# A change to a kernel

A Trainium2 kernel in Tile. Each change is traced through the code before it is run; then its result is given, and at the end why.

## The inputs

The reference program's inputs, by name, type and shape:

~~~text
x: float32 [1250, 512]
src: int32 [21250]
dst: int32 [21250]
edge_attr_64: float32 [21250, 64]
L0_gnn_Wq: float32 [512, 2048]
L0_gnn_bq: float32 [2048]
L0_gnn_Wk: float32 [512, 2048]
L0_gnn_bk: float32 [2048]
L0_gnn_Wv: float32 [512, 2048]
L0_gnn_bv: float32 [2048]
L0_gnn_Wskip: float32 [512, 2048]
L0_gnn_bskip: float32 [2048]
L0_gnn_Wlin: float32 [2048, 512]
L0_gnn_blin: float32 [512]
L0_gnn_gamma: float32 [512]
L0_gnn_beta: float32 [512]
L0_ffn_gate_w: float32 [4, 512]
L0_ffn_thr_w: float32 [1, 512]
L0_ffn_fc1_w: float32 [4, 512, 512]
L0_ffn_lora_A: float32 [4, 512, 16]
L0_ffn_lora_B: float32 [4, 16, 512]
L0_ffn_fc2_w: float32 [4, 512, 512]
L1_gnn_u: float32 [1, 16]
L1_gnn_W1: float32 [576, 1024]
L1_gnn_b1: float32 [1024]
L1_gnn_W2: float32 [1024, 512]
L1_gnn_b2: float32 [512]
L1_ffn_Wq: float32 [512, 512]
L1_ffn_bq: float32 [512]
L1_ffn_Wk: float32 [512, 512]
L1_ffn_bk: float32 [512]
L1_ffn_Wv: float32 [512, 512]
L1_ffn_bv: float32 [512]
L1_ffn_Wo: float32 [512, 512]
L1_ffn_bo: float32 [512]
L1_ffn_g1: float32 [512]
L1_ffn_beta1: float32 [512]
L1_ffn_g2: float32 [512]
L1_ffn_beta2: float32 [512]
L1_ffn_Wg: float32 [512, 8]
L1_ffn_bg: float32 [8]
L1_ffn_W1: float32 [8, 512, 256]
L1_ffn_b1: float32 [8, 256]
L1_ffn_W2: float32 [8, 256, 512]
L1_ffn_b2: float32 [8, 512]
~~~

## The kernel

This version passes the check below. Parts that the changes do not touch are left out, as marked.

~~~python
import math
from contextlib import ExitStack
import concourse.bass as bass
import concourse.tile as tile
from concourse import mybir
from concourse._compat import with_exitstack
from concourse.bass import ds
from concourse.masks import make_identity
F32 = mybir.dt.float32
F16 = mybir.dt.float16
I32 = mybir.dt.int32
AF = mybir.ActivationFunctionType
OP = mybir.AluOpType
AX = mybir.AxisListType
PSUM = bass.MemoryType.PSUM
DRAM = bass.MemoryType.DRAM
P = 128
N = 1250
D = 512
NB = 10
NP = NB * P
LAST = N - (NB - 1) * P
E = 21250
EA = 64
EP, EC = 125, 170
WR = 16
NW = NP // WR
WC = 3
WP = 112
WE = WC * WP
ER = -(-(WE + 31) // 32)
NG = NW // 2
AWIN = [8 * WE // P] * 9 + [-(-7 * WE // P)]
# ... lines 34 to 36 left out
EPS = 1e-5
SA = 4.0
SW = 32.0
SP = 4096.0
NSL = [(0, 417), (417, 417), (834, 416)]
def rows_of(b):
    return LAST if b == NB - 1 else P
class Ctx:
    pass
@with_exitstack
def body(ctx: ExitStack, tc: tile.TileContext, A, out, dbg=None):
    nc = tc.nc
    dbg = dbg or {}
    g = Ctx()
    consts = ctx.enter_context(tc.tile_pool(name="consts", bufs=1))
    dram = ctx.enter_context(tc.tile_pool(name="dram", bufs=1, space=DRAM))
    psum_es = ctx.enter_context(ExitStack())
    psum = psum_es.enter_context(tc.tile_pool(name="psum", bufs=2, space=PSUM))
    small = ctx.enter_context(tc.tile_pool(name="small", bufs=4))
    def bank(tag, name):
        return psum.tile([P, 512], F32, name=name, tag=tag, bufs=2)
    def split(hi, lo, src, scale):
        first = nc.scalar.activation(hi, src, AF.Copy, scale=float(scale))
        nc.vector.scalar_tensor_tensor(lo, src, float(scale), hi, op0=OP.mult, op1=OP.subtract)
        return first
    chains = {}
    def chain(key, ins):
        if key in chains:
            tc.add_manual_dep(ins.ins, chains[key].ins.name, mybir.DependencyInfo(
                mybir.DependencyClass.NoSync, mybir.DependencyReason.DATA), reason=key)
        chains[key] = ins
        return ins
    def split_bias(hi, lo, src, bias):
        nc.scalar.activation(hi, src, AF.Identity, bias=bias)
        nc.vector.scalar_tensor_tensor(lo, src, bias, hi, op0=OP.add, op1=OP.subtract)
    def split_relu(hi, lo, src):
        nc.scalar.activation(hi, src, AF.Relu)
        nc.vector.scalar_tensor_tensor(lo, src, 0.0, hi, op0=OP.max, op1=OP.subtract)
    def mm3(ps, lh, ll, rh, rl, start, stop):
        nc.tensor.matmul(ps, lh, rh, start=start, stop=False)
        nc.tensor.matmul(ps, lh, rl, start=False, stop=False)
        nc.tensor.matmul(ps, ll, rh, start=False, stop=stop)
    minus_half = consts.tile([P, 1], F32)
    nc.vector.memset(minus_half, -0.5)
    def ln_stats(src, eps, tag, n=P):
        st = small.tile([P, 6], F32, name="st", tag=tag + "st")
        nc.vector.bn_stats(st[:n], src)
        mv = small.tile([P, 2], F32, name="mv", tag=tag + "mv")
        nc.vector.bn_aggr(mv[:n], st[:n])
        ve = small.tile([P, 1], F32, name="ve", tag=tag + "ve")
        nc.vector.tensor_scalar(ve[:n], mv[:n, 1:2], float(eps), None, op0=OP.add)
        rs = small.tile([P, 1], F32, name="rs", tag=tag + "rs")
        nc.gpsimd.tensor_tensor(rs[:n], ve[:n], minus_half[:n], op=OP.pow)
        return mv[:n, 0:1], rs[:n]
    def layernorm(dst, src, eps, tag, n=P):
        mu, rs = ln_stats(src, eps, tag, n)
        nc.vector.tensor_scalar(dst, src, mu, rs, op0=OP.subtract, op1=OP.mult)
    def norm_affine(dst, src, gamma, add, eps, tag, n=P):
        mu, rs = ln_stats(src, eps, tag, n)
        nc.vector.scalar_tensor_tensor(dst, src, mu, gamma, op0=OP.subtract, op1=OP.mult)
        nc.vector.scalar_tensor_tensor(dst, dst, rs, add, op0=OP.mult, op1=OP.add)
    def row_bcast(pool, name, src, n):
        t = pool.tile([P, n], F32, name=name)
        nc.sync.dma_start(t, bass.AP(tensor=src.tensor, offset=src.offset, ap=[[0, P], [1, n]]))
        return t
    ident = consts.tile([P, P], F16)
    make_identity(nc, ident)
    onesf = consts.tile([P, 1], F32)
    nc.vector.memset(onesf, 1.0)
    xr = dram.tile([NP, 2 * D], F16, name="xr")
    ud = dram.tile([NP, 4], F32, name="ud")
    Ls = dram.tile([NP, N], F32, name="Ls")
    Gs = dram.tile([NP, 2 * EA + 1], F32, name="Gs")
    skd = dram.tile([NP, D], F32, name="skd")
    xbd = dram.tile([NP, D], F32, name="xbd")
    xad = dram.tile([NP, D], F32, name="xad")
    ghd = dram.tile([NP, P], F16, name="ghd")
# ... lines 114 to 128 stand in the diff
        nc.vector.tensor_copy(thc, thi[:, 1, 0:1])
        df = cp.tile([EP, EC + 1], F16, name="df")
# ... lines 131 to 140 stand in the diff
        hot = cp.tile([EP, NW], F16, name="hot")
# ... lines 142 to 163 stand in the diff
        nc.vector.scalar_tensor_tensor(st[:, :NW], pw[0:1, :NW], float(EC), ge, op0=OP.mult, op1=OP.subtract)
        nc.vector.tensor_scalar(st[:, :NW], st[:, :NW], 0.0, None, op0=OP.max)
        nc.vector.memset(st[:, NW:], float(E))
        over = cp.tile([1, NW], F32, name="over")
        nc.vector.tensor_tensor(over, st[:, 1:], st[:, :NW], op=OP.subtract)
        nc.vector.tensor_scalar(over, over, float(WE), None, op0=OP.is_gt)
# ... lines 170 to 179 stand in the diff
            nc.vector.tensor_scalar(ix[:, j:j + 1], ix[:, 0:1], j, None, op0=OP.add)
        wi = cp.tile([NW, ER, 32, 2], I32, name="wi")
# ... lines 182 to 187 stand in the diff
            nc.vector.tensor_scalar(bit[:, q:q + 1], stc, 16 >> q, 4 - q, op0=OP.bitwise_and, op1=OP.arith_shift_right)
        nc.vector.tensor_copy(on[:, 0], bit)
        nc.vector.tensor_scalar(on[:, 1], bit, -1.0, 1.0, op0=OP.mult, op1=OP.add)
        n = ER * 32
        cur, nxt, keep = (cp.tile([NW, 2, n], F16, name=m) for m in ("wcur", "wnxt", "wkeep"))
        nc.vector.tensor_copy(cur, wi.rearrange("w r e k -> w k (r e)"))
        for q in range(5):
            m, sh = n - (16 >> q), 16 >> q
            nc.vector.tensor_scalar(keep[:, :, :m], cur[:, :, :m], on[:, 1, q:q + 1], None, op0=OP.mult)
# ... lines 197 to 222 stand in the diff
            c = Ctx()
            c.IDX = one.tile([WP, WC, NW], I32, name="IDX")
            c.sta = one.tile([1, NB], I32, name="sta")
            c.badi = one.tile([1, 1], I32, name="badi")
            c.G = G
            c.W = [one.tile([P, 2, 4, D], F16, name=f"W{h}") for h in range(4)]
            c.sk = one.tile([P, 2, 4, D], F16, name="sk")
            c.TB = one.tile([P, 4, 4], F32, name="TB")
            c.brs = one.tile([4, 2, D], F16, name="brs")
            c.u = one.tile([P, 2, 4, 4], F16, name="u")
# ... lines 233 to 273 stand in the diff
                    nc.vector.tensor_copy(x.brl[:, :, 2 * v + k:2 * v + k + 1], bh[:, k, 2 + v, :, None])
            onesq = one.tile([P, P], F32, name="onesq")
            nc.vector.memset(onesq, 1.0)
            bb = one.tile([P, 4, 4], F32, name="bb")
            bs = one.tile([P, 4], F32, name="bs")
            nc.vector.tensor_tensor(bb.rearrange("p a b -> p (a b)"), bc[:, 0], bc[:, 1], op=OP.mult)
            nc.vector.tensor_reduce(bs, bb, axis=AX.X, op=OP.add)
# ... lines 281 to 392 stand in the diff
        nc.vector.reciprocal(cn, cn)
        sel = tmp.tile([P, 4], F16, name="sel")
        nc.vector.memset(sel, 1.0)
        for k in range(2):
            nc.vector.tensor_scalar(sel[:, k:k + 1], gsrc[:, 2 * EA:], 1.0, None, op0=OP.min)
        bb = slice(b * P, (b + 1) * P)
        nc.vector.tensor_tensor(gsrc[:, :EA], gsrc[:, :EA], gsrc[:, EA:2 * EA], op=OP.add)
        gh = tmp.tile([P, P], F16, name="gh")
        nc.scalar.activation(gh[:, :EA], gsrc[:, :EA], AF.Copy, scale=cn)
        nc.vector.scalar_tensor_tensor(gh[:, EA:], gsrc[:, :EA], cn, gh[:, :EA], op0=OP.mult, op1=OP.subtract)
        nc.sync.dma_start(ghd[bb, :], gh)
        return sel
    def turn_sel(tmp, sel):
        pt = psum.tile([4, P], F16, name="pt", tag="t")
        nc.tensor.transpose(pt, sel, ident)
        sT = tmp.tile([4, P], F16, name="sT")
        nc.vector.tensor_copy(sT, pt)
        return sT
    def biases(ps, sT, brs):
        nc.tensor.matmul(ps, sT, brs[:, 0], start=False, stop=False)
        nc.tensor.matmul(ps, sT, brs[:, 1], start=False, stop=True)
    EPA = EPS * (SA * SW) ** 2
    def sparse(es, x):
        G, W, TB, IDX = x.G, x.W, x.TB, x.IDX
        one = es.enter_context(tc.tile_pool(name="s1", bufs=1))
        s = Ctx()
        rid = one.tile([P, NG], F32, name="rid")
        U = one.tile([P, NG], F32, name="U")
        ph = one.tile([P, 2, WC, P], F16, name="sph")
        PTT = [one.tile([P, 2, WC, P], F16, name=f"ptt{i}") for i in range(2)]
        DB = [one.tile([P, WE], F16, name=f"db{i}") for i in range(3)]
        pe = one.tile([P, WE], F32, name="spe")
        XT = [one.tile([P, 2, WC, 8, WP], F16, name=f"xt{i}") for i in range(2)]
        TT = [one.tile([P, 2, 4, 8, WR, 4], F16, name="TT0")]
        xts = s.xts = [one.tile([P, 8, P], F16, name=f"xts{i}") for i in range(3)]
        XG = []
        def more(es):
            xp = es.enter_context(tc.tile_pool(name="sx", bufs=1))
            XG.extend(xp.tile([P, 2, WC, 2 * D], F16, name=f"xg{i}") for i in range(3))
            x.big = XG[:2]
        def tables():
            rid_i = one.tile([P, NG], I32, name="rid_i")
            pi = one.tile([P, 1], I32, name="pi")
            nc.gpsimd.iota(pi, pattern=[[1, 1]], base=0, channel_multiplier=1)
            pd = one.tile([P, 2], I32, name="pd")
            nc.vector.tensor_scalar(pd[:, 0:1], pi, 60, 2, op0=OP.bitwise_and, op1=OP.arith_shift_right)
            nc.vector.tensor_scalar(pd[:, 1:2], pi, 64, 2, op0=OP.bitwise_and, op1=OP.arith_shift_right)
            pdf = one.tile([P, 2], F32, name="pdf")
            nc.vector.tensor_copy(pdf, pd)
            nc.gpsimd.iota(rid_i, pattern=[[32, NG]], base=0, channel_multiplier=0)
            nc.vector.tensor_copy(rid, rid_i)
            nc.vector.tensor_scalar(rid, rid, pdf[:, 0:1], pdf[:, 1:2], op0=OP.add, op1=OP.add)
            uv = ud.rearrange("(g w d) h -> w (d h) g", w=2, d=WR)
            for w in range(2):
                nc.sync.dma_start(U[w * 64:w * 64 + 64], uv[w])
            nc.vector.memset(ph[:, :, :, WP:], 0.0)
        def load_dst(b, slot=None):
            nc.sync.dma_start_transpose(xts[b % 3 if slot is None else slot], xr[b * P:(b + 1) * P, :])
        def fetch_dst(g):
            nc.sync.dma_start(DB[g % 3], dwd[2 * g:2 * g + 2][:, None, :].to_broadcast([2, 64, WE]))
        def gather(g):
            for w in range(2):
                for c in range(WC):
                    q = 2 * g + w
                    nc.gpsimd.indirect_dma_start(out=XG[g % 4][:WP, w, c], out_offset=None, in_=xr[:, :],
                                                 in_offset=bass.IndirectOffsetOnAxis(ap=IDX[:, c, q:q + 1], axis=0))
        def turn(g):
            nc.sync.dma_start_transpose(XT[g % 2].rearrange("p w c k e -> p (w c k) e"), XG[g % 4][:WP].rearrange("p w c n -> p (w c n)"))
        def tnext(q):
            b, k = divmod(q, 4)
            if b >= NB:
                return
            xt, t = xts[b % 3], TT[b % 2]
            ps = bank("t", "pT")
            for m in range(4):
                h, j = divmod(4 * k + m, 4)
                for c in range(4):
                    mm3(ps[:, m * P:(m + 1) * P], G[h][:, 0, c, j * P:(j + 1) * P], G[h][:, 1, c, j * P:(j + 1) * P],
                        xt[:, c], xt[:, 4 + c], c == 0, c == 3)
            for m in range(4):
                h, j = divmod(4 * k + m, 4)
                src = ps[:, m * P:(m + 1) * P].rearrange("p (w d) -> p w d", d=WR)
                split_bias(t[:, 0, j, :, :, h], t[:, 1, j, :, :, h], src, TB[:, h, j:j + 1])
        def soft(g):
            t = TT[g // 4 % 2]
            ps = bank("S", "pS")
            for j in range(4):
                for a, k in ((0, 0), (0, 4), (1, 0)):
                    for w in range(2):
                        q = 2 * (g % 4) + w
                        nc.tensor.matmul(ps[w * 64:w * 64 + 64, :WE], t[:, a, j, q].rearrange("p d h -> p (d h)"),
                                         XT[g % 2][:, w, :, k + j], start=j == 0 and a == 0 and k == 0,
                                         stop=j == 3 and a == 1)
            nc.vector.tensor_scalar(pe, DB[g % 3], rid[:, g:g + 1], -BIG, op0=OP.not_equal, op1=OP.mult)
            mx = small.tile([P, 1], F32, name="mx")
            nc.vector.tensor_tensor_reduce(pe, ps[:, :WE], pe, op0=OP.add, op1=OP.max, scale=1.0, scalar=-BIG, accum_out=mx)
            nm = small.tile([P, 1], F32, name="nm")
            nc.vector.tensor_scalar(nm, mx, -SC, 1e20, op0=OP.mult, op1=OP.min)
            eb = small.tile([P, 1], F32, name="eb")
            uu = U[:, g:g + 1]
            nc.vector.tensor_scalar(eb, nm, uu, uu, op0=OP.subtract, op1=OP.add)
            den = small.tile([P, 1], F32, name="den")
            nc.scalar.activation(pe, pe, AF.Exp, bias=eb, scale=SC, accum_out=den)
            rc = small.tile([P, 1], F32, name="rc")
            nc.vector.tensor_scalar(den, den, 1e-30, 1.0 / SP, op0=OP.max, op1=OP.mult)
            nc.vector.reciprocal(rc, den)
            p2 = ph
            pv = pe.rearrange("p (c e) -> p c e", c=WC)
            nc.scalar.activation(p2[:, 0, :, :WP], pv, AF.Copy, scale=rc)
            nc.vector.scalar_tensor_tensor(p2[:, 1, :, :WP], pv, rc, p2[:, 0, :, :WP], op0=OP.mult, op1=OP.subtract)
        def turn_p(g):
            nc.sync.dma_start_transpose(PTT[g % 2].rearrange("p a c n -> p (a c) n"), ph.rearrange("p a c n -> p (a c n)"))
        def loop():
            with ExitStack() as es:
                one = es.enter_context(tc.tile_pool(name="l1", bufs=1))
                two = es.enter_context(tc.tile_pool(name="l2", bufs=2))
                es.enter_context(tc.manual_schedule())
                XG.append(one.tile([P, 2, WC, 2 * D], F16, name="xg3"))
                TT.append(one.tile([P, 2, 4, 8, WR, 4], F16, name="TT1"))
                ZT = [one.tile([P, 8, 4, P], F16, name=f"ZT{i}") for i in range(2)]
                ZR, PO, FIN, OUT = {}, {}, {}, {}
                gam = row_bcast(one, "gam", A["L0_gnn_gamma"], D)
                def zgroup(g):
                    pt = PTT[g % 2]
                    ps = bank("z", "pz")
                    for c in range(WC):
                        for a, k in ((0, 0), (0, 1), (1, 0)):
                            for w in range(2):
                                ww = slice(w * 64, w * 64 + 64)
                                nc.tensor.matmul(ps[ww], pt[:WP, a, c, ww], XG[g % 4][:WP, w, c, k * D:(k + 1) * D],
# ... lines 523 to 527 left out
                def skip(b, i):
                    if i == 0:
                        PO[b] = bank("fo", "po")
                    xt = xts[b % 3]
                    mm3(PO[b], xt[:, i], xt[:, 4 + i], x.sk[:, 0, i], x.sk[:, 1, i], i == 0, False)
# ... lines 533 to 552 left out
                at = one.tile([P, AC, 2 * EA + 1], F16, name="at")
                nc.vector.memset(at[:, :, 2 * EA:], 1.0)
                WI, WA, RV, GT, OD = {}, {}, {}, {}, {}
                def attr_load(q):
# ... lines 557 to 565 left out
                    src = A["edge_attr_64"][ds(RV[b], P * w), :].rearrange("(p c) e -> p c e", c=w)
# ... lines 567 to 634 left out
        s.more, s.tables, s.load_dst, s.fetch_dst, s.gather = more, tables, load_dst, fetch_dst, gather
        s.turn, s.tnext, s.soft, s.turn_p, s.loop = turn, tnext, soft, turn_p, loop
        return s
    def dense(x):
        with ExitStack() as es:
            fp = es.enter_context(tc.tile_pool(name="gen", bufs=2))
            cp = es.enter_context(tc.tile_pool(name="gen1", bufs=1))
# ... lines 642 to 688 left out
        with ExitStack() as es:
            one = es.enter_context(tc.tile_pool(name="q1", bufs=1))
            two = es.enter_context(tc.tile_pool(name="q2", bufs=2))
# ... lines 692 to 701 left out
            for h in range(4):
                for b in range(NB):
# ... lines 704 to 734 left out
                    pt = one.tile([P, 2, NB, P], F16, name="qPT")
# ... lines 736 to 765 left out
                    else:
                        xi = two.tile([P, D], F32, name="qx")
# ... lines 768 to 794 left out
    def load_w(pool, raws, name, src, nk, width, scale=SW, t=None, tag="rw"):
        if t is None:
            t = pool.tile([P, 2, nk, width], F16, name=name)
        step = max(1, 1024 // width)
# ... lines 799 to 827 left out
    def norm_T(b, pool):
        y = pool.tile([P, D], F32, name="yn")
        layernorm(y, xs[:, b], EPS, "n")
        yr = pool.tile([P, 2, D], F16, name="yr")
# ... lines 832 to 834 left out
    def stage_b(es, raws, f1):
        one = es.enter_context(tc.tile_pool(name="b1", bufs=1))
        two = es.enter_context(tc.tile_pool(name="b2", bufs=2))
        sm = es.enter_context(tc.tile_pool(name="bsm", bufs=4))
# ... lines 839 to 847 left out
        cf = one.tile([P, 2, D], F16, name="cf")
# ... lines 849 to 853 left out
        def gate(b):
# ... lines 855 to 874 left out
            ws = sm.tile([P, 2], F32, name="gws2")
# ... lines 876 to 881 left out
        for s in range(5):
            n0 = s * 256
            w2 = [gate(2 * s), gate(2 * s + 1)]
# ... lines 885 to 906 left out
            for o in range(2):
# ... lines 908 to 915 left out
                lh = sm.tile([P, P], F16, name="lh")
                split(lh[:, :64], lh[:, 64:], l2f, SA)
                pt = psum.tile([P, P], F16, name="ptl", tag="S")
# ... lines 919 to 925 left out
    def stage_c(es, raws, b2):
        one = es.enter_context(tc.tile_pool(name="c1", bufs=1, side="right"))
        two = es.enter_context(tc.tile_pool(name="c2", bufs=2, side="right"))
# ... lines 929 to 933 left out
        w1 = load_w(one, raws, "w1", A["L1_gnn_W1"], 4, 1024)
# ... lines 935 to 943 left out
        w2 = load_w(one, raws, "w2", A["L1_gnn_W2"], 8, D)
# ... lines 945 to 976 left out
    def values(vp, raws, wqk, vhl):
        v1 = vp
        wv = load_w(v1, raws, "Wv", A["L1_ffn_Wv"], 4, D)
# ... lines 980 to 986 left out
        for b in range(NB):
# ... lines 988 to 994 left out
            pr = ps.rearrange("p (h d) -> p h d", h=8)
            split(vhl[:, b, :, 0], vhl[:, b, :, 1], pr, 1.0 / SW)
    def attention(dl, wqk, bqk, vhl):
        with ExitStack() as es:
            qk = es.enter_context(tc.tile_pool(name="atqk", bufs=2, side="right"))
            big = es.enter_context(tc.tile_pool(name="atbig", bufs=5, side="right"))
            at = es.enter_context(tc.tile_pool(name="at1", bufs=1, side="right"))
            two = es.enter_context(tc.tile_pool(name="at2", bufs=2, side="right"))
            sm = es.enter_context(tc.tile_pool(name="dsm", bufs=4, side="right"))
# ... lines 1004 to 1008 left out
            QS, KD, PTD, CX, PE = {}, {}, {}, {}, {}
            scale = 0.125 / (SA * SW) ** 2
            hlp = dl.enter_context(tc.tile_pool(name="dhl", bufs=1))
            def proj(hp):
                QS[hp] = qk.tile([P, 2, NP], F16, name="qs")
                KD[hp] = qk.tile([P, 2, 2, NP], F16, name="kd")
                for v in range(2):
# ... lines 1016 to 1024 left out
                    for e in range(2):
                        src = slice(e * 64, e * 64 + 64)
# ... lines 1027 to 1061 left out
            def av(hp, e, s):
                pt = PTD[hp, e, s]
# ... lines 1064 to 1109 left out
    def attn_out(es, ctxT, ps3):
        two = es.enter_context(tc.tile_pool(name="ao2", bufs=2))
        one = es.enter_context(tc.tile_pool(name="ao1", bufs=1))
        sm = es.enter_context(tc.tile_pool(name="aosm", bufs=4))
# ... lines 1114 to 1116 left out
        g1 = row_bcast(one, "g1", A["L1_ffn_g1"], D)
# ... lines 1118 to 1120 left out
        def fin(b):
# ... lines 1122 to 1131 left out
            yr = two.tile([P, 2, D], F16, name="yr")
# ... lines 1133 to 1151 left out
    def moe():
        with ExitStack() as es:
            wp = es.enter_context(tc.tile_pool(name="mow", bufs=1, side="right", reuse_waits="tile"))
# ... lines 1155 to 1203 left out
            slot = mo.tile([P, NB], I32, name="slot")
# ... lines 1205 to 1297 left out
    raws = rs_.enter_context(tc.tile_pool(name="raws", bufs=3, side="right"))
# ... lines 1299 to 1314 left out
    wqk = [wp.tile([P, 2, 4, D], F16, name=n) for n in ("wq", "wk")]
    with tc.tile_pool(name="dv", bufs=1) as vp:
# ... lines 1317 to 1373 left out
~~~

## The check

Each version is built for the chip and then run in the instruction-level simulator with its race detector on. The run must end, and the outputs must be finite and agree with the reference within bounds. A version can fail by a data race, a semaphore race, a deadlock, NaN or inf, wrong values, a read of memory that it has not written, or a refusal by the build. The simulator fills memory that was never written with NaN and refuses most reads of bytes that still belong to an earlier tile. Tile gives a tile its slot at its first write; tiles of one tag take their slots in the order in which the code first writes them, while other ready work may be reordered; a deadlock over slots is found when the kernel is built. The race detector takes semaphore waits and drains, with what follows from them, as order. Queue order serves between TensorE's matmuls and transposes, except in the row-tile case below; on another engine it does not order a compute instruction's write after an earlier compute instruction's read, whatever the distance. It also counts as data races, when nothing orders them, two engines on one PSUM bank and 32-partition quadrant, reads included; two matmuls from different row tiles of one tiling mode into one bank and quadrant; and two Pool instructions in which different Q7 cores both read or both write the same 16 partitions, the cores being counted from each operand's start partition. A wait on an engine's compute instruction covers its earlier compute instructions. Most reads of SBUF or PSUM bytes last written under another tensor's name are refused, padding included.

## Change 1, to the kernel above

~~~diff
--- before.py
+++ after.py
@@ -114,15 +114,16 @@
     cfd = dram.tile([P, 2, D], F16, name="cfd")
     dwd = dram.tile([NW, WE], F16, name="dwd")
     SC = 1.0 / (math.sqrt(D) * SA * SA * SW)
-    def edge_windows(cp, stc, sta, badi):
+    def edge_windows(cp, x):
         di = cp.tile([EP, EC + 1], I32, name="di")
         d = A["ends"][1]
-        nc.sync.dma_start(di[:EP - 1], bass.AP(tensor=d.tensor, offset=d.offset, ap=[[EC, EP - 1], [1, EC + 1]]))
-        nc.sync.dma_start(di[EP - 1:, :EC], bass.AP(tensor=d.tensor, offset=d.offset + EC * (EP - 1), ap=[[EC, 1], [1, EC]]))
-        nc.sync.dma_start(di[EP - 1:, EC:], bass.AP(tensor=d.tensor, offset=d.offset + E - 1, ap=[[1, 1], [1, 1]]))
+        nc.scalar.dma_start(di[:EP - 1], bass.AP(tensor=d.tensor, offset=d.offset, ap=[[EC, EP - 1], [1, EC + 1]]))
+        nc.scalar.dma_start(di[EP - 1:, :EC], bass.AP(tensor=d.tensor, offset=d.offset + EC * (EP - 1), ap=[[EC, 1], [1, EC]]))
+        nc.scalar.dma_start(di[EP - 1:, EC:], bass.AP(tensor=d.tensor, offset=d.offset + E - 1, ap=[[1, 1], [1, 1]]))
         thi = cp.tile([P, 2, NW], I32, name="thi")
         nc.gpsimd.iota(thi[:, 0], pattern=[[WR, NW]], base=0, channel_multiplier=0)
         nc.gpsimd.iota(thi[:, 1], pattern=[[0, NW]], base=0, channel_multiplier=WR)
+        yield
         thr = cp.tile([P, NW], F16, name="thr")
         nc.vector.tensor_copy(thr, thi[:, 0])
         thc = cp.tile([P, 1], F32, name="thc")
@@ -131,10 +132,10 @@
         nc.vector.tensor_copy(df, di)
         ends2 = cp.tile([EP, 2], F32, name="ends2")
         nc.vector.tensor_copy(ends2, di[:, 0:EC + 1:EC])
-        junk = cp.tile([EP, EC], F32, name="junk")
-        nc.vector.tensor_tensor(junk, df[:, :EC], df[:, 1:], op=OP.is_gt)
+        junk = cp.tile([P, EC], F32, name="junk")
+        nc.vector.tensor_tensor(junk[:EP], df[:, :EC], df[:, 1:], op=OP.is_gt)
         viol = cp.tile([EP, 1], F32, name="viol")
-        nc.vector.tensor_reduce(viol, junk, axis=AX.X, op=OP.add)
+        nc.vector.tensor_reduce(viol, junk[:EP], axis=AX.X, op=OP.add)
         cmp = cp.tile([EP, 2, NW], F16, name="cmp")
         for k in range(2):
             nc.vector.tensor_scalar(cmp[:, k], thr[:EP], ends2[:, k:k + 1], None, op0=OP.is_gt)
@@ -142,22 +143,26 @@
         nc.vector.tensor_tensor(hot, cmp[:, 0], cmp[:, 1], op=OP.subtract)
         one16 = cp.tile([EP, 1], F16, name="one16")
         nc.vector.memset(one16, 1.0)
-        pc = bank("S", "pc")
+        yield
+        pc = bank("t", "pc")
         nc.tensor.matmul(pc[:NW, :EC], hot, df[:, :EC], start=True, stop=True)
         nc.tensor.matmul(pc[:NW, EC:EC + 1], cmp[:, 0], one16, start=True, stop=True)
         nc.tensor.matmul(pc[0:1, EC + 1:EC + 2], onesf[:EP], viol, start=True, stop=True)
+        yield
         cg = cp.tile([NW, 2], F16, name="cg")
         gef = cp.tile([NW, 1], F32, name="gef")
-        jw = cp.tile([NW, EC], F32, name="jw")
-        nc.vector.tensor_scalar(jw, pc[:NW, :EC], thc[:NW], None, op0=OP.is_ge, op1=OP.add, accum_out=gef)
+        nc.vector.tensor_scalar(junk[:NW], pc[:NW, :EC], thc[:NW], None, op0=OP.is_ge, op1=OP.add, accum_out=gef)
         nc.vector.tensor_copy(cg[:, 0:1], pc[:NW, EC:EC + 1])
         nc.vector.tensor_copy(cg[:, 1:2], gef)
         sf = cp.tile([NW, 1], F32, name="sf")
         nc.vector.scalar_tensor_tensor(sf, pc[:NW, EC:EC + 1], float(EC), gef, op0=OP.mult, op1=OP.subtract)
-        nc.vector.tensor_scalar(stc, sf, 0.0, None, op0=OP.max)
-        pw = bank("S", "pw")
+        x.stc = cp.tile([NW, 1], I32, name="stc")
+        nc.vector.tensor_scalar(x.stc, sf, 0.0, None, op0=OP.max)
+        yield
+        pw = bank("t", "pw")
         for k in range(2):
             nc.tensor.matmul(pw[0:1, k * NW:(k + 1) * NW], cg[:, k:k + 1], ident[:NW, :NW], start=True, stop=True)
+        yield
         st = cp.tile([1, NW + 1], F32, name="st")
         ge = cp.tile([1, NW], F32, name="ge")
         nc.vector.tensor_copy(ge, pw[0:1, NW:2 * NW])
@@ -170,10 +175,12 @@
         bad = cp.tile([1, 2], F32, name="bad")
         nc.vector.tensor_reduce(bad[:, 0:1], over, axis=AX.X, op=OP.add)
         nc.vector.tensor_tensor(bad[:, 1:2], bad[:, 0:1], pc[0:1, EC + 1:EC + 2], op=OP.add)
-        nc.vector.tensor_copy(badi, bad[:, 1:2])
-        nc.vector.tensor_scalar(sta[:, :NB - 1], st[:, 0:NW - 8:8], float(E - AWIN[0] * P), None, op0=OP.min)
-        nc.vector.tensor_scalar(sta[:, NB - 1:], st[:, NW - 8:NW - 7], float(E - AWIN[-1] * P), None, op0=OP.min)
-    def window_ends(cp, stc, IDX):
+        nc.vector.tensor_copy(x.badi, bad[:, 1:2])
+        nc.vector.tensor_scalar(x.sta[:, :NB - 1], st[:, 0:NW - 8:8], float(E - AWIN[0] * P), None, op0=OP.min)
+        nc.vector.tensor_scalar(x.sta[:, NB - 1:], st[:, NW - 8:NW - 7], float(E - AWIN[-1] * P), None, op0=OP.min)
+        yield
+    def window_ends(cp, x):
+        stc = x.stc
         ix = cp.tile([NW, ER], I32, name="ix")
         nc.vector.tensor_scalar(ix[:, 0:1], stc, 5, None, op0=OP.arith_shift_right)
         for j in range(1, ER):
@@ -182,6 +189,7 @@
         for j in range(ER):
             nc.gpsimd.indirect_dma_start(out=wi[:, j].rearrange("w e k -> w (e k)"), out_offset=None, in_=A["pairs"],
                                          in_offset=bass.IndirectOffsetOnAxis(ap=ix[:, j:j + 1], axis=0))
+        yield
         bit = cp.tile([NW, 5], I32, name="bit")
         on = cp.tile([NW, 2, 5], F32, name="on")
         for q in range(5):
@@ -197,26 +205,15 @@
             nc.vector.scalar_tensor_tensor(nxt[:, :, :m], cur[:, :, sh:n], on[:, 0, q:q + 1], keep[:, :, :m], op0=OP.mult, op1=OP.add)
             n = m
             cur, nxt = nxt, cur
-        ww = cp.tile([NW, 2, WC, WP], F16, name="ww")
+        ww = nxt.rearrange("w k n -> w (k n)")[:, :2 * WE].rearrange("w (k c p) -> w k c p", k=2, c=WC)
         nc.vector.tensor_copy(ww, cur[:, :, :WE].rearrange("w k (p c) -> w k c p", c=WC))
-        nc.sync.dma_start(dwd, ww[:, 1].rearrange("w c p -> w (c p)"))
+        nc.scalar.dma_start(dwd, ww[:, 1].rearrange("w c p -> w (c p)"))
+        yield
         for c in range(WC):
             pt = psum.tile([WP, NW], F16, name="pti", tag="S")
             nc.tensor.transpose(pt, ww[:, 0, c], ident[:NW, :NW])
-            nc.vector.tensor_copy(IDX[:, c], pt)
-    def load_split(spl, raws, src, r0, name, add_eye=False, step=2, eng=None):
-        t = spl.tile([P, 2, 4, D], F16, name=name, tag="spl")
-        for k in range(0, 4, step):
-            load_piece(raws, t, src, r0, k, step, add_eye, eng)
-        return t
-    def load_piece(raws, t, src, r0, k, step, add_eye=False, eng=None):
-        r = raws.tile([P, 2, D], F32, name="raw", tag="raw")
-        chain("ld", (eng or nc.gpsimd).dma_start(r[:, :step], src[r0 + k * P:r0 + (k + step) * P, :].rearrange("(k p) n -> p k n", p=P)))
-        if add_eye:
-            for q in range(step):
-                c = k + q
-                nc.vector.tensor_tensor(r[:, q, c * P:(c + 1) * P], r[:, q, c * P:(c + 1) * P], ident, op=OP.add)
-        chain("sp", split(t[:, 0, k:k + step], t[:, 1, k:k + step], r[:, :step], SW))
+            nc.vector.tensor_copy(x.IDX[:, c], pt)
+        yield
     def stage_a(G):
         with ExitStack() as es:
             one = es.enter_context(tc.tile_pool(name="a1", bufs=1))
@@ -233,41 +230,82 @@
             c.cst = one.tile([P, 4], F32, name="cst")
             c.brl = one.tile([P, 16, 4], F16, name="brl")
             s = sparse(es, c)
-            fold_scores(c, s)
-            s.more(es)
-            fold_values(c, s)
+            fold(c, s, es)
             flag = nc.values_load(c.badi[0:1, 0:1], min_val=0, max_val=E + NW)
             with tc.If(flag > 0) as cmp:
                 dense(c)
             with cmp.Else():
                 s.loop()
-    def prod(l, r, done):
-        for i in range(4):
-            ps = bank("fo", "pf")
-            for c in range(4):
-                mm3(ps, l[:, 0, c, i * P:(i + 1) * P], l[:, 1, c, i * P:(i + 1) * P], r[:, 0, c], r[:, 1, c],
-                    c == 0, c == 3)
-            done(i, ps)
-    def fold_scores(x, s):
-        with ExitStack() as es:
-            one = es.enter_context(tc.tile_pool(name="f1", bufs=1))
-            two = es.enter_context(tc.tile_pool(name="f2", bufs=2))
-            raws = es.enter_context(tc.tile_pool(name="fraw", bufs=5))
-            spl = es.enter_context(tc.tile_pool(name="fspl", bufs=3))
-            G = x.G
-            stc = one.tile([NW, 1], I32, name="stc")
-            wq, wk = (spl.tile([P, 2, 4, D], F16, name=n, tag="spl") for n in ("wq", "wk"))
-            for k in range(4):
-                for t, n in ((wq, "wqT"), (wk, "wkT")):
-                    load_piece(raws, t, A[n], 0, k, 1, eng=nc.sync)
-            pgs = [bank(t, "pg0") for t in ("fo", "fo", "z", "z")]
-            for c in range(4):
-                for i in range(4):
-                    mm3(pgs[i], wq[:, 0, c, i * P:(i + 1) * P], wq[:, 1, c, i * P:(i + 1) * P], wk[:, 0, c], wk[:, 1, c],
-                        c == 0, c == 3)
-            bc = one.tile([P, 4, 16], F32, name="bc")
-            bh = one.tile([P, 2, 4, 16], F16, name="bh")
-            nc.scalar.dma_start(bc, A["bcols"])
+    def fold(x, s, es):
+        G = x.G
+        wes = es.enter_context(ExitStack())
+        raws = wes.enter_context(tc.tile_pool(name="fraw", bufs=4, side="right"))
+        spl = wes.enter_context(tc.tile_pool(name="fspl", bufs=4, side="right"))
+        tmp = wes.enter_context(tc.tile_pool(name="ftmp", bufs=1, side="right"))
+        fes = wes.enter_context(ExitStack())
+        one = fes.enter_context(tc.tile_pool(name="f1", bufs=1))
+        two = fes.enter_context(tc.tile_pool(name="f2", bufs=2))
+        man = wes.enter_context(ExitStack())
+        man.enter_context(tc.manual_schedule())
+        todo, pieces, loaded = [], [], []
+        clock = Ctx()
+        clock.pe, clock.dve, clock.live = 6.0, 5.0, 0
+        def aux(cost, fn, *a):
+            todo.append((cost, fn, a))
+        def step():
+            cost, fn, a = todo.pop(0)
+            fn(*a)
+            clock.dve += cost
+        def until(cond):
+            while not cond():
+                step()
+        def unit(pe, dve, fn, *a):
+            fn(*a)
+            clock.pe += pe
+            clock.dve += dve
+            while todo and clock.dve + todo[0][0] <= clock.pe and not (todo[0][1] is piece and full()):
+                step()
+        def ahead(n=1):
+            for _ in range(min(n, len(pieces))):
+                w, src, r0, k, n_, eye = pieces.pop(0)
+                r = raws.tile([P, 2, D], F32, name="raw", tag="raw")
+                nc.sync.dma_start(r[:, :n_], src[r0 + k * P:r0 + (k + n_) * P, :].rearrange("(k p) n -> p k n", p=P))
+                loaded.append((w, r, k, n_, eye))
+        def full():
+            if not loaded:
+                ahead()
+            return loaded[0][0].t is None and clock.live == 4
+        def retire(*ws):
+            clock.live -= len(ws)
+        def piece():
+            assert not full()
+            w, r, k, n, eye = loaded.pop(0)
+            if w.t is None:
+                w.t = spl.tile([P, 2, 4, D], F16, name="wspl", tag="spl")
+                clock.live += 1
+            if eye:
+                for q in range(n):
+                    c = k + q
+                    nc.vector.tensor_tensor(r[:, q, c * P:(c + 1) * P], r[:, q, c * P:(c + 1) * P], ident, op=OP.add)
+            split(w.t[:, 0, k:k + n], w.t[:, 1, k:k + n], r[:, :n], SW)
+            w.done = k + n
+            ahead()
+        def weight(src, r0, eye=False, step=2):
+            w = Ctx()
+            w.t, w.done = None, 0
+            for k in range(0, 4, step):
+                pieces.append((w, src, r0, k, step, eye))
+                aux(0.58 * step, piece)
+            return w
+        def ready(w, n=4):
+            until(lambda: w.done >= n)
+        bc = one.tile([P, 4, 16], F32, name="bc")
+        bh = one.tile([P, 2, 4, 16], F16, name="bh")
+        bet = one.tile([P, D], F32, name="bet")
+        lb = one.tile([P, 4, 4, 16], F32, name="lb")
+        lbs = one.tile([P, 2, 4, 4, 64], F16, name="lbs")
+        nc.gpsimd.memset(lbs, 0.0)
+        def columns():
             split(bh[:, 0], bh[:, 1], bc, SA)
             for v in range(2):
                 for k in range(2):
@@ -281,112 +319,188 @@
             pcst = bank("S", "pcst")
             nc.tensor.matmul(pcst[:, :4], onesq, bs, start=True, stop=True)
             nc.vector.tensor_scalar(x.cst, pcst[:, :4], 1.0 / math.sqrt(D), None, op0=OP.mult)
-            def vec(w, b, h, dst_fn):
-                pb = bank("S", "pb")
+        def lora():
+            for e in range(4):
+                o = slice(e * 16, e * 16 + 16)
+                split(lbs[:, 0, e, :, o], lbs[:, 1, e, :, o], lb[:, e], SW)
+        XI, ST = {}, {}
+        def norm_load(b):
+            if b < NB:
+                n = rows_of(b)
+                XI[b] = two.tile([P, D], F32, name="xi", bufs=3)
+                if n < P:
+                    nc.vector.memset(XI[b], 0.0)
+                nc.scalar.dma_start(XI[b][:n], A["x"][b * P:b * P + n, :])
+        def norm_stats(b):
+            if b < NB:
+                ST[b] = ln_stats(XI[b], EPS, "a")
+        def norm_rows(b):
+            y = one.tile([P, D], F32, name="y")
+            mu, rs = ST.pop(b)
+            nc.vector.tensor_scalar(y, XI[b], mu, rs, op0=OP.subtract, op1=OP.mult)
+            nc.gpsimd.tensor_tensor(XI[b], XI[b], bet, op=OP.add)
+            nc.sync.dma_start(xbd[b * P:(b + 1) * P, :], XI.pop(b))
+            yr = two.tile([P, 2, D], F16, name="yr")
+            split(yr[:, 0], yr[:, 1], y, SA)
+            nc.sync.dma_start(xr[b * P:(b + 1) * P, :], yr)
+            norm_stats(b + 1)
+            norm_load(b + 3)
+        def part(dst, w1, w2, i):
+            ps = bank("fo", "pf")
+            l, r = w1.t, w2.t
+            for c in range(4):
+                mm3(ps, l[:, 0, c, i * P:(i + 1) * P], l[:, 1, c, i * P:(i + 1) * P], r[:, 0, c], r[:, 1, c], c == 0, c == 3)
+            split(dst[:, 0, i], dst[:, 1, i], ps, 1.0 / SW)
+        def first(pgs, w1, w2, c):
+            l, r = w1.t, w2.t
+            for i in range(4):
+                mm3(pgs[i], l[:, 0, c, i * P:(i + 1) * P], l[:, 1, c, i * P:(i + 1) * P], r[:, 0, c], r[:, 1, c], c == 0, c == 3)
+        def vecs(w1, w2, h):
+            pb = bank("S", "pb")
+            for v, w in enumerate((w2.t, w1.t)):
                 for j in range(4):
                     for c in range(4):
                         q = h * 4 + c
-                        mm3(pb[:, j:j + 1], w[:, 0, c, j * P:(j + 1) * P], w[:, 1, c, j * P:(j + 1) * P],
-                            bh[:, 0, b, q:q + 1], bh[:, 1, b, q:q + 1], c == 0, c == 3)
-                dst_fn(pb[:, :4])
-            def norm_rows(b):
-                n = rows_of(b)
-                xi = two.tile([P, D], F32, name="xi")
-                if n < P:
-                    nc.vector.memset(xi, 0.0)
-                nc.sync.dma_start(xi[:n], A["x"][b * P:b * P + n, :])
-                y = two.tile([P, D], F32, name="y")
-                layernorm(y, xi, EPS, "a")
-                yr = two.tile([P, 2, D], F16, name="yr")
-                split(yr[:, 0], yr[:, 1], y, SA)
-                nc.sync.dma_start(xr[b * P:(b + 1) * P, :], yr)
-                nc.gpsimd.tensor_tensor(xi, xi, bet, op=OP.add)
-                nc.sync.dma_start(xbd[b * P:(b + 1) * P, :], xi)
-            bet = row_bcast(one, "bet", A["L0_gnn_beta"], D)
-            for h in range(4):
-                if h > 0:
-                    wq = load_split(spl, raws, A["wqT"], h * D, "wq")
-                    wk = load_split(spl, raws, A["wkT"], h * D, "wk")
-                    prod(wq, wk, lambda i, ps: split(G[h][:, 0, i], G[h][:, 1, i], ps, 1.0 / SW))
-                else:
-                    for i in range(4):
-                        split(G[0][:, 0, i], G[0][:, 1, i], pgs[i], 1.0 / SW)
-                vec(wk, 0, h, lambda p: nc.vector.tensor_copy(x.TB[:, h], p))
-                vec(wq, 1, h, lambda p: split(x.u[:, 0, :, h], x.u[:, 1, :, h], p, 1.0 / SA))
-                if h == 0:
-                    edge_windows(one, stc, x.sta, x.badi)
-                    window_ends(one, stc, x.IDX)
-                for b in range(3 * h, min(3 * h + 3, NB)):
-                    norm_rows(b)
-            for b in range(NB):
-                s.load_dst(b, 1 + b % 2)
-                xt = s.xts[1 + b % 2]
-                pr = bank("S", "pr")
-                for i in range(4):
-                    mm3(pr[:, :4], xt[:, i], xt[:, 4 + i], x.u[:, 0, i], x.u[:, 1, i], i == 0, i == 3)
-                ut = two.tile([P, 4], F32, name="ut")
-                nc.vector.scalar_tensor_tensor(ut, pr[:, :4], 1.0 / (SA * SW * math.sqrt(D)), x.cst, op0=OP.mult, op1=OP.add)
-                nc.sync.dma_start(ud[b * P:(b + 1) * P, :], ut)
-            lb = one.tile([P, 4, 4, 16], F32, name="lb")
-            nc.gpsimd.dma_start(lb, A["loraBT"].rearrange("e (k p) r -> p e k r", p=P))
-            lbs = one.tile([P, 2, 4, 4, P], F16, name="lbs")
-            nc.gpsimd.memset(lbs, 0.0)
-            for e in range(4):
-                for q in range(2):
-                    o = q * 64 + e * 16
-                    split(lbs[:, 0, e, :, o:o + 16], lbs[:, 1, e, :, o:o + 16], lb[:, e], SW)
-            pc = bank("z", "pcf")
-            for e in range(4):
-                f2 = load_split(spl, raws, A["fc2T"][e], 0, "f2")
-                for k in range(4):
-                    mm3(pc, lbs[:, 0, e, k], lbs[:, 1, e, k], f2[:, 0, k], f2[:, 1, k], e == 0 and k == 0, e == 3 and k == 3)
-            cf = one.tile([P, 2, D], F16, name="cf")
-            split(cf[:, 0], cf[:, 1], pc, 1.0 / SW)
-            nc.sync.dma_start(cfd, cf)
-    def fold_values(x, s):
-        with ExitStack() as es:
-            one = es.enter_context(tc.tile_pool(name="g1", bufs=1))
-            two = es.enter_context(tc.tile_pool(name="g2", bufs=2))
-            raws = es.enter_context(tc.tile_pool(name="graw", bufs=3))
-            spl = es.enter_context(tc.tile_pool(name="gspl", bufs=4))
-            s.load_dst(0)
-            s.load_dst(1)
-            s.tables()
-            for q in range(4):
-                s.tnext(q)
-            bls = one.tile([4, D], F32, name="bls")
-            nc.vector.memset(bls, 0.0)
-            nc.sync.dma_start(bls[2:3], A["L0_gnn_blin"][None])
-            brow = one.tile([4, D], F32, name="brow")
-            nc.vector.tensor_scalar(brow, bls, SA * SW, None, op0=OP.mult)
-            psk = [bank(t, "psk") for t in ("t", "t", "z", "z")]
-            for h in range(4):
-                wl = load_split(spl, raws, A["L0_gnn_Wlin"], h * D, "wl", add_eye=h == 0)
-                ws = load_split(spl, raws, A["wsT"], h * D, "ws")
-                for i in range(4):
-                    for c in range(4):
-                        mm3(psk[i], ws[:, 0, c, i * P:(i + 1) * P], ws[:, 1, c, i * P:(i + 1) * P], wl[:, 0, c], wl[:, 1, c],
-                            h == 0 and c == 0, h == 3 and c == 3)
-                wv = load_split(spl, raws, A["wvT"], h * D, "wv")
-                prod(wv, wl, lambda i, ps: split(x.W[h][:, 0, i], x.W[h][:, 1, i], ps, 1.0 / SW))
-                pb = bank("S", "pbr")
-                for c in range(4):
-                    lh = x.brl[:, h * 4 + c]
-                    nc.tensor.matmul(pb[:4], lh, wl[:, 0, c], start=c == 0, stop=False)
-                    nc.tensor.matmul(pb[:4], lh, wl[:, 1, c], start=False, stop=c == 3)
-                nc.vector.tensor_tensor(brow, brow, pb[:4], op=OP.add)
-                if h == 0:
-                    for g in range(3):
-                        s.gather(g)
-                        s.fetch_dst(g)
-                    s.turn(0)
-                    s.turn(1)
-                if h == 2:
-                    s.soft(0)
-                    s.turn_p(0)
+                        mm3(pb[:, 4 * v + j:4 * v + j + 1], w[:, 0, c, j * P:(j + 1) * P], w[:, 1, c, j * P:(j + 1) * P],
+                            bh[:, 0, v, q:q + 1], bh[:, 1, v, q:q + 1], c == 0, c == 3)
+            nc.vector.tensor_copy(x.TB[:, h], pb[:, :4])
+            split(x.u[:, 0, :, h], x.u[:, 1, :, h], pb[:, 4:8], 1.0 / SA)
+        UT = {}
+        def alone(b):
+            xt = s.xts[1 + b % 2]
+            pr = bank("S", "pr")
             for i in range(4):
-                split(x.sk[:, 0, i], x.sk[:, 1, i], psk[i], 1.0 / SW)
-            split(x.brs[:, 0], x.brs[:, 1], brow, 1.0)
+                mm3(pr[:, :4], xt[:, i], xt[:, 4 + i], x.u[:, 0, i], x.u[:, 1, i], i == 0, i == 3)
+            ut = tmp.tile([P, 4], F32, name="ut", bufs=2)
+            nc.vector.scalar_tensor_tensor(ut, pr[:, :4], 1.0 / (SA * SW * math.sqrt(D)), x.cst, op0=OP.mult, op1=OP.add)
+            nc.scalar.dma_start(ud[b * P:(b + 1) * P, :], ut)
+        def skip(psk, wl, ws, h, i):
+            l, r = ws.t, wl.t
+            for c in range(4):
+                mm3(psk[i], l[:, 0, c, i * P:(i + 1) * P], l[:, 1, c, i * P:(i + 1) * P], r[:, 0, c], r[:, 1, c],
+                    h == 0 and c == 0, h == 3 and c == 3)
+        def rows(wl, h, brow):
+            pb = bank("S", "pbr")
+            for c in range(4):
+                lh = x.brl[:, h * 4 + c]
+                nc.tensor.matmul(pb[:4], lh, wl.t[:, 0, c], start=c == 0, stop=False)
+                nc.tensor.matmul(pb[:4], lh, wl.t[:, 1, c], start=False, stop=c == 3)
+            nc.vector.tensor_tensor(brow, brow, pb[:4], op=OP.add)
+        def lora2(pc, e, f2):
+            for k in range(4):
+                mm3(pc[:64], lbs[:, 0, e, k], lbs[:, 1, e, k], f2.t[:, 0, k], f2.t[:, 1, k], e == 0 and k == 0, e == 3 and k == 3)
+        ew = edge_windows(one, x)
+        wins = window_ends(one, x)
+        qk = [None] * 4
+        qk[0] = Ctx(), Ctx()
+        for w in qk[0]:
+            w.t, w.done = None, 0
+        for k in range(4):
+            for w, n in zip(qk[0], ("wqT", "wkT")):
+                pieces.append((w, A[n], 0, k, 1, False))
+                aux(0.58, piece)
+        ahead(4)
+        next(ew)
+        nc.scalar.dma_start(bc, A["bcols"])
+        for b in range(3):
+            norm_load(b)
+        nc.scalar.dma_start(bet, bass.AP(tensor=A["L0_gnn_beta"].tensor, offset=A["L0_gnn_beta"].offset, ap=[[0, P], [1, D]]))
+        nc.scalar.dma_start(lb, A["loraBT"].rearrange("e (k p) r -> p e k r", p=P))
+        aux(1.5, next, ew)
+        aux(0.9, columns)
+        aux(1.0, norm_stats, 0)
+        qk[1] = weight(A["wqT"], D), weight(A["wkT"], D)
+        aux(1.0, next, ew)
+        for b in range(3):
+            aux(1.9, norm_rows, b)
+        aux(1.0, next, wins)
+        qk[2] = weight(A["wqT"], 2 * D), weight(A["wkT"], 2 * D)
+        aux(1.0, next, ew)
+        for b in range(3, 6):
+            aux(1.9, norm_rows, b)
+        aux(6.0, next, wins)
+        qk[3] = weight(A["wqT"], 3 * D), weight(A["wkT"], 3 * D)
+        for b in range(6, NB):
+            aux(1.9, norm_rows, b)
+        aux(1.2, lora)
+        f2 = [weight(A["fc2T"][e], 0) for e in range(4)]
+        vals = []
+        for h in range(4):
+            vals.append((weight(A["L0_gnn_Wlin"], h * D, eye=h == 0), weight(A["wsT"], h * D), weight(A["wvT"], h * D)))
+        pgs = [bank(t, "pg0") for t in ("fo", "fo", "z", "z")]
+        for c in range(4):
+            for w in qk[0]:
+                ready(w, c + 1)
+            unit(2.56, 0, first, pgs, *qk[0], c)
+        for i in range(4):
+            unit(0, 0.6, split, G[0][:, 0, i], G[0][:, 1, i], pgs[i], 1.0 / SW)
+        unit(2.5, 0.2, vecs, *qk[0], 0)
+        retire(*qk[0])
+        next(ew)
+        for h in range(1, 4):
+            for w in qk[h]:
+                ready(w)
+            for i in range(4):
+                unit(2.56, 0.6, part, G[h], *qk[h], i)
+            unit(2.5, 0.2, vecs, *qk[h], h)
+            retire(*qk[h])
+            if h == 1:
+                next(ew)
+            if h == 2:
+                next(wins)
+        pc = bank("z", "pcf")
+        for e in range(4):
+            ready(f2[e])
+            if e == 0:
+                s.load_dst(0, 1)
+                s.load_dst(1, 2)
+            unit(2.56, 0, lora2, pc, e, f2[e])
+            retire(f2[e])
+        for b in range(NB):
+            unit(0.3, 0.1, alone, b)
+            if b + 2 < NB:
+                s.load_dst(b + 2, 1 + b % 2)
+        cf = one.tile([64, 2, D], F16, name="cf")
+        split(cf[:, 0], cf[:, 1], pc[:64], 1.0 / SW)
+        for q in range(2):
+            nc.scalar.dma_start(cfd[q * 64:q * 64 + 64], cf)
+        fes.close()
+        s.more(es)
+        s.load_dst(0)
+        s.load_dst(1)
+        s.tables()
+        for g in range(3):
+            s.gather(g)
+            s.fetch_dst(g)
+        brow = tmp.tile([4, D], F32, name="brow")
+        nc.vector.memset(brow, 0.0)
+        nc.sync.dma_start(brow[2:3], A["L0_gnn_blin"][None])
+        nc.vector.tensor_scalar(brow, brow, SA * SW, None, op0=OP.mult)
+        for q in range(4):
+            unit(2.56, 1.1, s.tnext, q)
+        psk = [bank(t, "psk") for t in ("t", "t", "z", "z")]
+        for h in range(4):
+            wl, ws, wv = vals[h]
+            ready(wl)
+            ready(ws)
+            if h == 1:
+                s.turn(0)
+                s.turn(1)
+            for i in range(4):
+                unit(2.56, 0, skip, psk, wl, ws, h, i)
+            retire(ws)
+            unit(1.7, 0.6, rows, wl, h, brow)
+            ready(wv)
+            for i in range(4):
+                unit(2.56, 0.6, part, x.W[h], wv, wl, i)
+            retire(wl, wv)
+            if h == 2:
+                s.soft(0)
+                s.turn_p(0)
+        for i in range(4):
+            split(x.sk[:, 0, i], x.sk[:, 1, i], psk[i], 1.0 / SW)
+        split(x.brs[:, 0], x.brs[:, 1], brow, 1.0)
+        wes.close()
     def counts(tmp, b, gsrc):
         cn = tmp.tile([P, 1], F32, name="cn")
         nc.vector.tensor_scalar(cn, gsrc[:, 2 * EA:], 1.0, None, op0=OP.max)
~~~

### Trace

1. Hunks in order.
 - `edge_windows(cp, x)`: a generator; `di` loads move to the scalar queue; `junk` grows to [P, EC] and is reused in place of `jw`; `pc` and `pw` go from tag "S" to "t"; `x.stc` is a tile of f1; six yields.
 - `window_ends(cp, x)`: three yields; `ww` becomes a view of `nxt`; the `dwd` store moves to scalar.
 - `load_split`, `load_piece`, `prod`, `fold_scores` and `fold_values` are removed. `fold` replaces them under `tc.manual_schedule()`: right-side pools fraw 4, fspl 4 and ftmp; left pools f1 and f2, closed halfway; a Python clock placing `aux` work between `unit`s.
 - `lbs` narrows from P to 64 columns, `cf` to 64 rows, with two stores to `cfd`. `vecs` uses one bank for both vectors. `brow` is scaled in place.

2. Generator order. `x.stc` is assigned in ew's fourth stage, and `stc = x.stc` runs at the first `next(wins)`. Could the clock run wins too early? Clock run:
 - c=0: two pieces take dve to 6.16, pe 8.56, then four pieces to 8.48.
 - c=1: pe 11.12, two pieces to 9.64; ew at 11.14 does not fit.
 - c=2: pe 13.68, ew(2), columns and stats to 13.04.
 - c=3: pe 16.24, two pieces to 15.36.
 - Four splits bring dve to 17.76; `vecs` gives pe 18.74, and 19.12 does not fit.
 - Direct `next(ew)`: stage 3, the `pc` matmuls.
 - h=1: two pieces to 20.28; during the second part ew(4) runs and sets `x.stc`; rows 0 to 2 follow, then wins(1) at 30.58 under pe 31.48.
 So wins(1) comes after ew(4). `columns` runs before the first `vecs`, so `bh` is written.

3. Remaining stages. After h=1 the direct call is ew(5), the `pw` matmuls, whose `cg` comes from stage 4. In h=2 ew(6) runs. The direct `next(wins)` at h=2 is only stage 2, because `aux(6.0, next, wins)` still stands behind rows 3 to 5 (row 5 would end at 44.52 against 44.22). The queued call then does the transposes, inside `ready(qk[3])`. Six ew calls meet six yields and three wins calls meet three, so there is no StopIteration. `IDX` is complete before `s.gather`.

4. The view `ww`. ER = 12, so `nxt` holds 2*384 = 768 elements per partition and `[:2 * WE]` is 672. After five swaps `nxt` is the tile last read at q=4, and `cur` holds 384-31 = 353 valid columns, more than 336. Can the copy write `nxt` before the q=4 reads end? The copy reads `cur`, which the q=4 `scalar_tensor_tensor` wrote, so Tile's wait on that instruction covers its reads and the earlier ones.

5. `junk` reuse. `junk[:NW]` is written by DVE after the reduction read `junk[:EP]`. The reduction makes `viol`, the third matmul waits for it, and the DVE write reads `pc` and waits for PE. The chain orders them.

6. PSUM. Tags t, S, z and fo have two banks each. `pgs` holds fo, fo, z, z and is split before `part` or `pcf`. `pc` (t) lives until ew(6), `pw` is the other t; `tnext` comes later, and `psk` after it. In h=0..3 `psk` holds t, t, z, z; `part` uses fo, `rows` and `soft` use S. No bank is requested whose last reader comes later in program order.
 In `vecs` eight column groups share `pb`, one open at a time. The Trainium skill's PSUM page says a first matmul clears bits but not data, so finished columns survive. The DVE copy and ACT split read that bank from two engines; Tile serialises same-bank pairs within a tensor.

7. Slots of "spl". `full()` refuses a fifth live weight, and `piece` asserts it. Is `ready` ever blocked? At h=3 the live set is q, k, f2[0] and f2[1]; `retire` leaves two, and `ready(f2[0])` needs nothing beyond them. In the value phase the order is wl, ws, wv, next wl: at most three are needed at once. `ws` retires before `wl`, so the next `ws` needs any free slot, which a free pool gives. Each retire follows the last emitted read.

8. raws: four loads are ahead; each `piece` emits its split before `ahead()` requests a slot. For its raw slot the SP load waits on earlier splits. `norm_load(b + 3)` on ACT waits for the `xbd` store, emitted earlier on SP. No cycle appears.

9. Data written before read. XI[9]: 98 rows loaded after a memset of all 128. `norm_stats(b + 1)` uses a load issued up front or two rows earlier. `xr` rows 0 to 9 precede `ready(f2[0])` in `todo`, hence precede `load_dst(0, 1)`. `alone(b)` reads `xts[1 + b % 2]`, refilled for b+2 after it: b=0 slot 1, b=1 slot 2, b=9 slot 2. `tables` follows all `ud` stores. `lbs` gets a memset, then `lora` before f2. The 64-row product stored twice equals the former duplicate columns.

10. f1 closes after `cf` is stored. Uses afterwards: `brow` is in ftmp, `brl` and `TB` in a1. `bet`, `bh`, `XI` and `x.stc` are no longer read. XG takes those bytes behind Tile's releases, and gathers write all [:WP] that `turn` reads.

11. Space, in bytes per partition. G 32768; a1 about 44370; s1 about 44380; XG 36864; right side 16384+32768+2048+64 = 51264. Sum about 209650; consts 320 and `small` perhaps 1200 to 1900, giving about 211200 to 211900 against 212992 (208 KiB, as the SBUF page gives approximately). f1+f2 are about 24544+10240 = 34784, less than XG, so the first phase is smaller. It fits, narrowly; pools in left-out lines could alter this.

12. Legality. Scalar-queue DMAs carry no cast, transposes stay on sync, Pool touches only SBUF. The arguments match the old ones: `part(G[h], wq, wk)`, `part(x.W[h], wv, wl)`, `wk` with v=0 into TB, `wq` with v=1 into u. Whether left-out lines of `dense` call removed helpers is not printed.

13. Weighing. No certain fault follows from the printed lines. The riskiest new access is `x.stc` in `window_ends`, closed by `next(ew)` after the first `vecs` together with the `todo` order; the second is the SBUF total, with about 1 KiB to spare. The forecast is a pass, with a space refusal as the chief remaining danger.

Verdict before the run: it passes the check (chance of passing: 76 in 100).

### Result

The version passed the check.

## Why change 1 passed

A near version deadlocked:

~~~text
DeadlockException: Deadlock detected!
Tile wspl_2018 (needed by I-2019, InstActivation from kernel.py::59) is waiting for a slot of tag 'spl' of pool 'fspl' (bufs=4); all of that tag's slots are held by wspl_1889, wspl_1947, wspl_1971, wspl_1995.
Tile pf_2122 (needed by I-2123, InstMatmult from kernel.py::76) is waiting for a slot of tag 'fo' of pool 'psum' (bufs=2); all of that tag's slots are held by pf_2092, pf_2107.
Tile raw_2021 (needed by I-2022, InstDMACopy from kernel.py::272) is waiting for a slot of tag 'raw' (without tag= or offset=, a tile's tag is its name) of pool 'fraw' (bufs=4); all of that tag's slots are held by raw_1974, raw_1978, raw_1998, raw_2016.
[cut]
~~~

From that version to this one:

~~~diff
--- before.py
+++ after.py
@@ -250,5 +250,5 @@
         todo, pieces, loaded = [], [], []
         clock = Ctx()
-        clock.pe, clock.dve = 6.0, 5.0
+        clock.pe, clock.dve, clock.live = 6.0, 5.0, 0
         def aux(cost, fn, *a):
             todo.append((cost, fn, a))
@@ -264,5 +264,5 @@
             clock.pe += pe
             clock.dve += dve
-            while todo and clock.dve + todo[0][0] <= clock.pe:
+            while todo and clock.dve + todo[0][0] <= clock.pe and not (todo[0][1] is piece and full()):
                 step()
         def ahead(n=1):
@@ -272,10 +272,16 @@
                 nc.sync.dma_start(r[:, :n_], src[r0 + k * P:r0 + (k + n_) * P, :].rearrange("(k p) n -> p k n", p=P))
                 loaded.append((w, r, k, n_, eye))
-        def piece():
+        def full():
             if not loaded:
                 ahead()
+            return loaded[0][0].t is None and clock.live == 4
+        def retire(*ws):
+            clock.live -= len(ws)
+        def piece():
+            assert not full()
             w, r, k, n, eye = loaded.pop(0)
             if w.t is None:
                 w.t = spl.tile([P, 2, 4, D], F16, name="wspl", tag="spl")
+                clock.live += 1
             if eye:
                 for q in range(n):
@@ -430,4 +436,5 @@
             unit(0, 0.6, split, G[0][:, 0, i], G[0][:, 1, i], pgs[i], 1.0 / SW)
         unit(2.5, 0.2, vecs, *qk[0], 0)
+        retire(*qk[0])
         next(ew)
         for h in range(1, 4):
@@ -437,4 +444,5 @@
                 unit(2.56, 0.6, part, G[h], *qk[h], i)
             unit(2.5, 0.2, vecs, *qk[h], h)
+            retire(*qk[h])
             if h == 1:
                 next(ew)
@@ -448,4 +456,5 @@
                 s.load_dst(1, 2)
             unit(2.56, 0, lora2, pc, e, f2[e])
+            retire(f2[e])
         for b in range(NB):
             unit(0.3, 0.1, alone, b)
@@ -480,8 +489,10 @@
             for i in range(4):
                 unit(2.56, 0, skip, psk, wl, ws, h, i)
+            retire(ws)
             unit(1.7, 0.6, rows, wl, h, brow)
             ready(wv)
             for i in range(4):
                 unit(2.56, 0.6, part, x.W[h], wv, wl, i)
+            retire(wl, wv)
             if h == 2:
                 s.soft(0)
~~~

The likeliest place to break is the `spl` tag: four slots, and `unit` may place a later weight's split ahead of work that still reads the earlier weights. In the near version the loop tested only `clock.dve + todo[0][0] <= clock.pe`. Its message shows `wspl_2018` waiting for a slot at activation I-2019 while four earlier `wspl` tiles hold all four. `pf_2122` waits for a `fo` bank held by `pf_2092` and `pf_2107`. Likely those two banks wait for ACT splits queued behind I-2019, while matmuls still to come must run before a `wspl` slot is released; the cut message does not print that edge.

Here `not (todo[0][1] is piece and full())` holds a piece back when it needs a new tile and `clock.live == 4`. Each `retire` stands after the last emitted reader of its weight, so a fifth tile is requested only behind those readers. Forced steps are safe too: `todo` is first-in first-out, so at each `ready` the unretired weights before the needed one are at most two, and `assert not full()` holds. The rule comes from the code (`bufs=4`, manual schedule) and the message.

On a chip. No chip run of this version is shown, and a pass in the simulator leaves that open.

The trace in hindsight. The forecast was right; step 7 decided it. One part of it is false: "At h=3 the live set is q, k, f2[0] and f2[1]; `retire` leaves two". Rows 6 to 9 and `lora` stand before the `f2` pieces in `todo`. At h=3 `ready` takes dve to 55.16; after `vecs` it is 57.76 against pe 56.96, so nothing is prefetched: the live set is q and k, and `retire` leaves 0. The conclusion stands, since `ready` still finds a slot. The clock in steps 2 and 3 recounts correctly. Step 11 guessed at `small`; step 12 left helper calls in unprinted lines of `dense` open. The passing build settles both the space total and the calls.

To carry over. When a hand-ordered schedule prefetches into a pool with few slots, check that each request for a new tile is emitted after the last reader of the slot it reuses, and that forced steps cannot request one more than the pool holds.
